# A change to a kernel

A Trainium2 kernel in raw Bass. Each change is traced through the code before it is run; then its result is given, and at the end why.

## The inputs

From the reference program:

~~~python
kernel_name = 'mk_prb_d1_jaxref_r2_24aaca'
_drawn_inputs = setup_inputs
def setup_inputs(seed: int=0):
    np.random.seed(seed)
    _w = jnp.asarray
    def _L0_attn_setup():
        import jax, jax.numpy as jnp
        import numpy as np
        EMB = 512
        HEADS = 16
        HEAD_DIM = EMB // HEADS
        key = jax.random.key(seed)
        ks = jax.random.split(key, 5)
        B, N = (2, 1024)
        x = jax.random.normal(ks[0], (B, N, EMB), dtype=jnp.float32)
        lim_qkv = 1.0 / np.sqrt(EMB)
        qkv_w = jax.random.uniform(ks[1], (3 * EMB, EMB), minval=-lim_qkv, maxval=lim_qkv, dtype=jnp.float32)
        qkv_b = jax.random.uniform(ks[2], (3 * EMB,), minval=-lim_qkv, maxval=lim_qkv, dtype=jnp.float32)
        proj_w = jax.random.uniform(ks[3], (EMB, EMB), minval=-lim_qkv, maxval=lim_qkv, dtype=jnp.float32)
        proj_b = jax.random.uniform(ks[4], (EMB,), minval=-lim_qkv, maxval=lim_qkv, dtype=jnp.float32)
        return {'x': x, 'qkv_w': qkv_w, 'qkv_b': qkv_b, 'proj_w': proj_w, 'proj_b': proj_b}
    _L0_attn_in = _L0_attn_setup()
    def _L0_ffn_setup():
        import jax, jax.numpy as jnp
        import numpy as np
        TOP_K = 2
        key = jax.random.key(seed)
        ks = jax.random.split(key, 6)
        B, S, D, E = (8, 2048, 512, 8)
        s = 1.0 / np.sqrt(D)
        return {'x': jax.random.normal(ks[0], (B, S, D), dtype=jnp.float32), 'Wr': jax.random.normal(ks[1], (D, E), dtype=jnp.float32) * s, 'br': jnp.zeros((E,), dtype=jnp.float32), 'W1': jax.random.normal(ks[2], (E, D, D), dtype=jnp.float32) * s, 'b1': jnp.zeros((E, D), dtype=jnp.float32), 'W2': jax.random.normal(ks[3], (E, D, D), dtype=jnp.float32) * s, 'b2': jnp.zeros((E, D), dtype=jnp.float32)}
    _L0_ffn_in = _L0_ffn_setup()
    _d = {'L0_attn_x': _L0_attn_in['x'], 'L0_attn_qkv_w': _L0_attn_in['qkv_w'], 'L0_attn_qkv_b': _L0_attn_in['qkv_b'], 'L0_attn_proj_w': _L0_attn_in['proj_w'], 'L0_attn_proj_b': _L0_attn_in['proj_b'], 'L0_ffn_Wr': _L0_ffn_in['Wr'], 'L0_ffn_br': _L0_ffn_in['br'], 'L0_ffn_W1': _L0_ffn_in['W1'], 'L0_ffn_b1': _L0_ffn_in['b1'], 'L0_ffn_W2': _L0_ffn_in['W2'], 'L0_ffn_b2': _L0_ffn_in['b2']}
    _x0 = _d['L0_attn_x']
    _d['L0_attn_x'] = jax.random.normal(jax.random.fold_in(jax.random.key(seed), 1), (4, 2048, 512), dtype=_x0.dtype)
    del _x0
    return _d
def setup_inputs(seed=0):
    import zlib
    import numpy as np
    out = dict(_drawn_inputs(seed))
    spreads = {'L0_ffn_br': (0.0, 0.1), 'L0_ffn_b1': (0.0, 0.1), 'L0_ffn_b2': (0.0, 0.1)}
    factors = {'L0_attn_qkv_w': 3.531, 'L0_attn_qkv_b': 4.175, 'L0_attn_proj_b': 3.037}
    for name, (base, spread) in spreads.items():
        noise = np.random.default_rng([zlib.crc32(name.encode()), seed]).standard_normal(out[name].shape)
        drawn = base * np.exp(spread * noise) if base else spread * noise
        out[name] = jnp.asarray(drawn.astype(out[name].dtype))
    for name, factor in factors.items():
        out[name] = (out[name] * factor).astype(out[name].dtype)
    return out
~~~

## The kernel

This version passes the check below. Parts that the changes do not touch are left out, as marked.

~~~python
import concourse.bass as bass
from concourse import mybir
from collections import namedtuple
from contextlib import ExitStack
F32 = mybir.dt.float32
F32R = mybir.dt.float32r
U32 = mybir.dt.uint32
ALU = mybir.AluOpType
ACT = mybir.ActivationFunctionType
AX = mybir.AxisListType
P = 128
B, N, C = 4, 2048, 512
H, D = 16, 32
E = 8
EPS = 1e-5
SCALE = float(D) ** -0.5
CC = C // P
TOK = 512
NCH = N // TOK
TT = TOK // P
HQ = H // 4
NQ = B * HQ
KT = N // P
def since(base, count):
    return max(base + count, 0) if isinstance(base, int) else base + count
Front = namedtuple("Front", "at space ident ident_ok ones unit_max row_max shift head_ld q_ld unit_ready bank_read max_done rows_ready "
                            "shift_done shift_ld ones_ok")
def next_place(nc):
    return -(-nc.sbuf_base // 32) * 32
def front_keys(front):
    return front.space[0:3 * D + 1, 0:4 * N].rearrange("p (h n) -> p h n", n=N)
def front_queries(front, qc):
    at = 4 * N + qc * 4 * TOK
    return front.space[0:3 * D + 1, at:at + 4 * TOK].rearrange("p (h n) -> p h n", n=TOK)
def dense_stage(nc, front, x, x0, wqkvT, qk_bT, v_b, wr, br, w1, b1T, w2, b2, proj_b, qh_d, ql_d, kh_d, kl_d, v_d, y_d):
    NW = 3 * C
    WP = 2 * C
    ORDER = ["qk"] * 8 + ["v"] * 4 + ["h", "h", "t"] * 4
    PER = {k: ORDER.count(k) for k in ("qk", "v", "h", "t")}
    ctx = ExitStack()
    with ctx:
        def sb(name, shape, dt):
            return ctx.enter_context(nc.sbuf_tensor(name, shape, dt))
        def sem(name):
            return ctx.enter_context(nc.semaphore(name))
        wq_flat = [front.space[:, i * CC * NW:(i + 1) * CC * NW] for i in range(2)]
        wq_hi, wq_lo = (w.rearrange("p (c n) -> p c n", n=NW) for w in wq_flat)
# ... lines 48 to 54 stand in the diff
        h_hi = sb("h_hi", [P, 2, TOK], F32R)
        h_lo = sb("h_lo", [P, 2, TOK], F32R)
        qk_hi = sb("qk_hi", [P, 2, TOK], F32R)
        qk_lo = sb("qk_lo", [P, 2, TOK], F32R)
        v_out = sb("v_out", [P, 2, C], F32)
        y_out = sb("y_out", [P, 2, C], F32)
        x_res = sb("x_res", [P, 2, C], F32)
        v_bias = sb("v_bias", [P, C], F32)
        p_bias = sb("p_bias", [P, C], F32)
        y_bias = sb("y_bias", [P, C], F32)
        qk_bias = sb("qk_bias", [P, 8], F32)
        b1_sb = sb("b1_sb", [P, 2, CC], F32)
        ident, ident_ok = front.ident, front.ident_ok
# ... lines 68 to 77 left out
        br_sb = sb("br_sb", [B, E], F32)
        score = sb("score", [B, E], F32)
        top = sb("top", [B, E], F32)
        top_i = sb("top_i", [B, E], U32)
# ... lines 82 to 87 stand in the diff
        stage_ld = [sem(f"stage_ld{i}") for i in range(2)]
        flat_ld = [sem(f"flat_ld{i}") for i in range(3)]
        w_hi_done, w_lo_done = sem("w_hi_done"), sem("w_lo_done")
        x_ld = [sem(f"x_ld{i}") for i in range(TT)]
        ln_step, var_summed, var_ready, rstd_done, ln_done = sem("ln_step"), sem("var_summed"), sem("var_ready"), sem("rstd_done"), sem("ln_done")
        ready = {k: sem(f"{k}_ready") for k in ("qk", "v", "h", "t")}
        t_hi, t_lo = sem("t_hi"), sem("t_lo")
        qk_hi_done, qk_lo_done = sem("qk_hi_done"), sem("qk_lo_done")
        v_done, gelu_done, h_hi_done, h_lo_done, h_used = (
            sem(n) for n in ("v_done", "gelu_done", "h_hi_done", "h_lo_done", "h_used"))
        emptied = {"qk": qk_lo_done, "v": v_done, "h": gelu_done, "t": t_lo}
        o_ready, y_added, y_done = sem("o_ready"), sem("y_added"), sem("y_done")
        qk_st = [sem(f"qk_st{i}") for i in range(2)]
        v_st = [sem(f"v_st{i}") for i in range(2)]
        y_st = [sem(f"y_st{i}") for i in range(2)]
        res_ld = [sem(f"res_ld{i}") for i in range(2)]
        b1_ld, bias_half, bias_done = sem("b1_ld"), sem("bias_half"), sem("bias_done")
        NPRE = CC * NW // WP
        NEXP = 2 * 2 * CC * C // WP
# ... lines 107 to 129 left out
                return o_ready, b * NCH * TT + i * TT
            return h_used, since(b * NCH * 7, i * 7 + max(j - 1, 0))
        def bank_of_t(n):
            return n if n < TT else (8 + 4 + 3 * (n % TT) + 2) % 4
# ... lines 134 to 144 stand in the diff
                sp.dma_start(x0_sb, x0).then_inc(x0_ld, 16)
                for t in range(TT):
                    sp.dma_start(xt[:, t, :], x[t * P:(t + 1) * P, :]).then_inc(x_ld[t], 16)
                sp.dma_start(wr_sb[:, :, :], wr.rearrange("(c p) e -> p c e", p=P)).then_inc(const_ld, 16)
# ... lines 149 to 159 left out
                for t in range(TT):
                    sp.wait_ge(ready["t"], t + 1)
                    sp.dma_start(xt[:, t, :], x[TOK + t * P:TOK + (t + 1) * P, :]).then_inc(x_ld[t], 16)
# ... lines 163 to 165 left out
                def load_piece(b, pick, m):
                    e, mat, c2 = m // 4, m // 2 % 2, m % 2
                    sp.wait_ge(w_lo_done, b * NEXP + NPRE + m - 1)
                    src = (w1, w2)[mat][bass.ds(pick[e], 1), c2 * 2 * P:(c2 + 1) * 2 * P, :]
                    sp.dma_start(stage[:, m % 2, :].rearrange("p (c n) -> p c n", n=C),
# ... lines 171 to 176 stand in the diff
                        sp.wait_ge(qk_st[i], B * NCH * 4 * 32)
                    for qc in range(2):
# ... lines 179 to 185 stand in the diff
                def turn(b, last):
                    def load_first_bias(pick):
                        sp.wait_ge(gelu_done, b * NCH * PER["h"])
                        for e in range(2):
                            sp.dma_start(b1_sb[:, e, :], b1T[bass.ds(pick[e], 1), :, :].rearrange("a p c -> (a p) c")).then_inc(b1_ld, 16)
                    def load_second_bias(pick):
                        sp.wait_ge(y_added, b * NCH * TT)
                        for e in range(2):
# ... lines 194 to 199 stand in the diff
                            sp.wait_ge(qk_lo_done, b * NCH * 8 + i * 8 + m + 1)
                            sp.dma_start(hi_d[bass.ds(b * HQ + m % 4, 1), :, dst].rearrange("a p n -> (a p) n"),
                                         qk_hi[:, m % 2, :].bitcast(F32)).then_inc(qk_st[m % 2], 16)
                            sp.dma_start(lo_d[bass.ds(b * HQ + m % 4, 1), :, dst].rearrange("a p n -> (a p) n"),
                                         qk_lo[:, m % 2, :].bitcast(F32)).then_inc(qk_st[m % 2], 16)
# ... lines 205 to 211 left out
                        for t in range(TT):
                            sp.wait_ge(v_done, b * NCH * TT + i * TT + t + 1)
# ... lines 214 to 223 left out
                        if not (last and i >= NCH - 2):
                            for t in range(TT):
                                sp.wait_ge(ready["t"], b * NCH * TT + i * TT + TT + t + 1)
                                sp.dma_start(xt[:, t, :], x[bass.ds(tok + 2 * TOK + t * P, P), :]).then_inc(x_ld[t], 16)
# ... lines 228 to 236 left out
                        for t in range(TT):
                            if i == 0 and t < 2:
                                sp.wait_ge(bias_half, b + 1)
                            else:
                                sp.wait_ge(y_added, b * NCH * TT + i * TT + t - 1)
# ... lines 242 to 251 left out
                sp.dma_start(front_queries(front, 0)[3 * D:3 * D + 1, :, :].bitcast(F32), front.shift[:, :].bitcast(F32)).then_inc(front.shift_ld, 16)
                for i in range(2):
                    sp.wait_ge(qk_st[i], B * NCH * 4 * 32)
# ... lines 255 to 257 left out
            def _(pool):
                pool.memset(ident[:, :], 0.0).then_inc(zeroed, 1)
                pool.wait_ge(zeroed, 1)
                pool.affine_select(out=ident[:, :], in_=ident[:, :], compare_op=ALU.not_equal, fill=1.0, base=0,
                                   pattern=[[-1, P]], channel_multiplier=1).then_inc(ident_ok, 1)
                def inverse_deviation(rows, cols, count):
                    pool.wait_ge(var_ready, count)
                    pool.tensor_tensor(rstd[0:rows, 0:cols], var_eps[0:rows, 0:cols], minus_half[0:rows, 0:cols],
# ... lines 266 to 271 left out
                def turn(b, last):
                    for i in range(NCH):
                        if not (last and i == NCH - 1):
                            inverse_deviation(P, TT, b * NCH + i + 3)
                        for j in range(8):
# ... lines 277 to 281 left out
                            if last and i == NCH - 1 and 2 <= j < 6:
                                pool.wait_ge(ready["v"], B * NCH * TT)
                                pool.wait_ge(h_lo_done, b * NCH * 8 + n + 1)
                                pool.memset(front_keys(front)[3 * D:3 * D + 1, j - 2, :].bitcast(F32), 1.0).then_inc(front.ones_ok, 1)
                                pool.wait_ge(front.ones_ok, j)
                        for t in range(TT):
# ... lines 288 to 290 left out
                            pool.wait_ge(y_added, b * NCH * TT + n + 1)
# ... lines 292 to 295 left out
            def _(act):
                def transposed_hi(b, n, s, t):
                    act.wait_ge(ready["t"], b * NCH * TT + n + 1)
                    act.activation(xnT_hi[:, s, :, t * P:(t + 1) * P],
                                   rot[bank_of_t(n)][:, :].rearrange("p (c n) -> p c n", n=P), ACT.Copy).then_inc(t_hi, 1)
                def expert(b, m):
                    act.wait_ge(stage_ld[m % 2], 16 * (2 if m % 2 else 1) + 16 * (NEXP // 2 * b + m // 2 + 1))
                    if not is_first(b):
                        if m < 2:
                            act.wait_ge(ready["h"], b * NCH * 8 - 4)
                        elif m < 4:
                            act.wait_ge(h_used, b * NCH * 7 - 3)
                        elif m < 6:
                            act.wait_ge(ready["h"], b * NCH * 8)
# ... lines 310 to 313 left out
                for k in range(NPRE):
# ... lines 315 to 318 left out
                    act.activation(wq_hi[:, :, k * PW:(k + 1) * PW], pre_place[k], ACT.Copy).then_inc(w_hi_done, 1)
                def turn(b, last):
                    for i in range(NCH):
                        for m in range(8):
                            n = i * 8 + m
                            act.wait_ge(ready["qk"], b * NCH * 8 + n + 1)
                            if n == 0:
                                act.wait_ge(const_ld, 80)
                            act.wait_ge(qk_st[m % 2], since(b * NCH * 4 * 32, (n // 2) * 32))
                            act.activation(qk_hi[:, m % 2, :], rot[m % 4][:, :], ACT.Identity,
# ... lines 329 to 333 left out
                        for j in range(8):
# ... lines 335 to 337 left out
                            act.wait_ge(ready["h"], b * NCH * 8 + n + 1)
                            act.wait_ge(h_lo_done, since(b * NCH * 8, n - 1))
                            act.activation(h_f[:, j % 2, :], rot[bank_of_h(j, last and i == NCH - 1)][:, :], ACT.Gelu,
                                           bias=b1_sb[:, j // 4, j % 4:j % 4 + 1]).then_inc(gelu_done, 1)
# ... lines 342 to 351 left out
                act.wait_ge(front.rows_ready, 1)
                act.activation(front.shift[:, :], rot[0][0:4 * TT, 0:P], ACT.Copy, scale=-1.0).then_inc(front.shift_done, 1)
            @block.vector
            def _(dve):
                dve.wait_ge(x0_ld, 16)
                def combine(rows, cols, stepped, count):
                    r, c = slice(0, rows), slice(0, cols)
# ... lines 359 to 363 left out
                    dve.scalar_tensor_tensor(out=mean_gap[r, c], in0=mean_gap[r, c], scalar=C / 4.0, in1=mean_gap[r, c],
# ... lines 365 to 369 left out
                    dve.tensor_scalar(var_eps[r, c], var_eps[r, c], 1.0 / C, EPS, ALU.mult, ALU.add).then_inc(var_ready, 1)
# ... lines 371 to 384 left out
                def transposed_lo(b, n, s, t):
                    dve.wait_ge(t_hi, b * NCH * TT + n + 1)
                    dst = slice(t * P, (t + 1) * P)
                    dve.tensor_tensor(xnT_lo[:, s, :, dst], rot[bank_of_t(n)][:, :].rearrange("p (c n) -> p c n", n=P),
                                      xnT_hi[:, s, :, dst].bitcast(F32), ALU.subtract).then_inc(t_lo, 1)
# ... lines 390 to 396 stand in the diff
                                             scalar=0.5 if m // 2 % 2 else 1.0,
                                             in1=we_flat[0][:, m * WP:(m + 1) * WP].bitcast(F32),
                                             op0=ALU.mult, op1=ALU.subtract).then_inc(w_lo_done, 1)
# ... lines 400 to 407 left out
                dve.tensor_copy(x0T[:, :, :], rot[0][:, 0:CC * B].rearrange("p (c b) -> p c b", b=B)).then_inc(x0_sbd, 1)
                for t in range(TT):
                    norm_apply(0, 0, t)
                for k in range(NPRE):
# ... lines 412 to 415 left out
                    dve.tensor_tensor(wq_lo[:, :, k * PW:(k + 1) * PW], pre_place[k],
                                      wq_hi[:, :, k * PW:(k + 1) * PW].bitcast(F32), ALU.subtract).then_inc(w_lo_done, 1)
                    if k == 2:
                        dve.wait_ge(x0_sc, 1)
                        dve.wait_ge(const_ld, 80)
                        dve.tensor_tensor(score[:, :], acc[0][0:B, 0:E], br_sb[:, :], ALU.add).then_inc(x0_step, 1)
# ... lines 422 to 433 left out
                def turn(b, last):
                    for i in range(NCH):
                        for m in range(8):
                            n = i * 8 + m
                            dve.wait_ge(qk_hi_done, b * NCH * 8 + n + 1)
                            dve.wait_ge(qk_st[m % 2], since(b * NCH * 4 * 32, (n // 2) * 32))
                            dve.scalar_tensor_tensor(out=qk_lo[:, m % 2, :], in0=rot[m % 4][:, :], scalar=qk_bias[:, m:m + 1],
                                                     in1=qk_hi[:, m % 2, :].bitcast(F32), op0=ALU.add,
                                                     op1=ALU.subtract).then_inc(qk_lo_done, 1)
                            if i == 0 and is_first(b) and m in FIRST_M:
# ... lines 444 to 449 stand in the diff
                                elif m == 5:
                                    norm_combine(b, i + 1)
                                elif m >= 6:
                                    norm_apply(b, i + 1, 2 * (m - 6))
                                    norm_apply(b, i + 1, 2 * (m - 6) + 1)
                        for t in range(TT):
                            n = i * TT + t
# ... lines 457 to 462 stand in the diff
                            if end:
                                units(first_unit(j), UNITS[j][0])
                            dve.wait_ge(gelu_done, b * NCH * 8 + n + 1)
                            dve.wait_ge(*used_hidden(b, i, j))
# ... lines 467 to 472 stand in the diff
                                expert_lo(b, FIRST_J[j])
                            if i == 0 and not is_first(b) and j in LATE_J:
                                expert_lo(b, LATE_J[j])
# ... lines 476 to 479 left out
                        for t in range(TT):
                            n = i * TT + t
                            dve.wait_ge(o_ready, b * NCH * TT + n + 1)
                            dve.wait_ge(res_ld[t % 2], b * (NCH * TT // 2 + 1) * 16 + (n // 2 + 2) * 16)
# ... lines 484 to 495 stand in the diff
            def _(pe):
                pe.wait_ge(ident_ok, 1)
                pe.wait_ge(x0_norm, 1)
                for c in range(CC):
                    last_op = pe.transpose(rot[0][:, c * B:(c + 1) * B], x0_sb[:, c * P:(c + 1) * P], ident[0:B, 0:B])
                last_op.then_inc(x0_tr, 1)
                pe.wait_ge(x0_sbd, 1)
                def transpose_tile(b, n, t):
                    pe.wait_ge(ln_done, b * NCH * TT + n + 1)
                    for c in range(CC):
                        op = pe.transpose(rot[bank_of_t(n)][:, c * P:(c + 1) * P], xt[:, t, c * P:(c + 1) * P], ident[:, :])
                    op.then_inc(ready["t"], 1)
                def split_product(out, pairs, start, stop):
                    for k, ((lh, ll), (rh, rl)) in enumerate(pairs):
                        pe.matmul(out, lh, rh, start=start and k == 0, stop=False)
                        pe.matmul(out, lh, rl, start=False, stop=False)
                        op = pe.matmul(out, ll, rh, start=False, stop=stop and k == len(pairs) - 1)
                    return op
                for t in range(TT):
                    transpose_tile(0, t, t)
                pe.wait_ge(const_ld, 80)
                for c in range(CC):
                    last_op = pe.matmul(acc[0][0:B, 0:E], x0T[:, c, :], wr_sb[:, c, :], start=(c == 0), stop=(c == CC - 1))
# ... lines 519 to 534 stand in the diff
                        if j < 8:
                            if j < 2:
                                pe.wait_ge(v_done, B * NCH * TT - 3 + j)
                            else:
                                pe.wait_ge(gelu_done, B * NCH * 8 - 8 + j - 1)
                            e, cols = j // 4, slice(j % 4 * P, (j % 4 + 1) * P)
                            for c in range(CC):
                                op = split_product(rot[bank_of_h(j, True)][:, :], [((we_hi[:, e, 0, c, cols], we_lo[:, e, 0, c, cols]),
                                                                                    (xnT_hi[:, s, c, :], xnT_lo[:, s, c, :]))], c == 0, c == CC - 1)
                                if UNITS[j][0]:
                                    unit(n + c)
                            op.then_inc(ready["h"], 1)
                        n += UNITS[j][0]
                        if j > 0:
# ... lines 549 to 557 stand in the diff
                                                   k == 0, k == 7)
                                if k == 7:
                                    op.then_inc(o_ready, 1)
                                elif t == TT - 1:
# ... lines 562 to 574 stand in the diff
                        pe.wait_ge(t_hi, b * NCH * TT + (i + 1) * TT)
                        pe.wait_ge(t_lo, b * NCH * TT + (i + 1) * TT)
                        u = 0
                        for m in range(8):
                            if i == 0 and is_first(b):
                                pe.wait_ge(w_lo_done, m * P // PW + 1)
# ... lines 581 to 596 stand in the diff
                            continue
                        for j in range(9):
                            if j < 8:
                                if i == 0:
                                    pe.wait_ge(w_lo_done, b * NEXP + NPRE + j // 4 * 4 + 2)
                                pe.wait_ge(*used_bank(b, i, u, last))
                                e, cols = j // 4, slice(j % 4 * P, (j % 4 + 1) * P)
                                split_product(rot[u % 4][:, :], [((we_hi[:, e, 0, c, cols], we_lo[:, e, 0, c, cols]), (xnT_hi[:, s, c, :], xnT_lo[:, s, c, :]))
                                                                 for c in range(CC)], True, True).then_inc(ready["h"], 1)
# ... lines 606 to 611 left out
                            if j > 0:
# ... lines 613 to 617 left out
                                for t in range(TT):
                                    if k == 0 and i == 0 and is_first(b):
                                        pe.wait_ge(x0_step, 1)
                                    if k == 0:
                                        pe.wait_ge(y_added, since(b * NCH * TT, i * TT + t + 1 - TT))
                                    rows = slice(t * P, (t + 1) * P)
                                    op = split_product(acc[t][:, :], [((h_hi[:, k % 2, rows], h_lo[:, k % 2, rows]),
# ... lines 625 to 632 left out
def attention_stage(nc, front, qh_d, ql_d, kh_d, kl_d, v_d, inv_d, o_d, proj_wT, y_d, out):
    R = 3 * D
    QC = N // TOK
    UN = 4 * TT * (N // 512)
    NP = KT // 2
    QR = 4 * TOK // P
# ... lines 639 to 651 left out
    with ctx:
        def sb(name, shape, dt):
            return ctx.enter_context(nc.sbuf_tensor(name, shape, dt))
        def sem(name):
            return ctx.enter_context(nc.semaphore(name))
        keys1_at = next_place(nc)
        keys1 = sb("k_x1", [P, 4, N], F32R)
        queries_at = next_place(nc)
        queries = [sb(f"q_x{i}", [P, 4, TOK], F32R) for i in range(2, QC)]
        k_x = [front_keys(front), keys1[0:R + 1, :, :]]
        q_x = [front_queries(front, i) for i in range(2)] + [q[0:R + 1, :, :] for q in queries]
        v_sb = [sb(f"v_sb{i}", [P, KT, P], F32) for i in range(2)]
        p_sb = sb("p_sb", [P, SLOTS, 4, TOK], F32)
        p_pair = sb("p_pair", [P, 4, 4, TOK], F32)
        ident, ones, unit_max, row_max, shift = front.ident, front.ones, front.unit_max, front.row_max, front.shift
        o_raw = sb("o_raw", [P, TOK], F32)
        sum_raw = sb("sum_raw", [P, TOK], F32)
        o_inv = sb("o_inv", [P, TOK], F32)
        sum_t = sb("sum_t", [P, QR], F32)
        inv_t = sb("inv_t", [P, QR], F32)
        st_ps = [ctx.enter_context(nc.psum_tensor(f"st_ps{i}", [P, TOK], F32)) for i in range(SB)]
        mx_ps = [ctx.enter_context(nc.psum_tensor(f"mx_ps{i}", [P, 512], F32)) for i in range(RING)]
        o_ps = ctx.enter_context(nc.psum_tensor("o_ps", [P, TOK], F32))
        def old_keys(piece):
            return front.space[:, piece * CC * TOK:(piece + 1) * CC * TOK].rearrange("p (c n) -> p c n", n=TOK)
        def unrounded(name, at):
            return nc.alloc_sbuf_tensor_at(name, [P, CC, TOK], F32, offset=at)[:, :, :]
        piece = CC * TOK * 4
# ... lines 680 to 688 left out
        w_ld, w_hi_done, w_lo_done = sem("w_ld"), sem("w_hi_done_c"), sem("w_lo_done_c")
        first_ld, first_hi, last_joined = sem("first_ld"), sem("first_hi"), sem("last_joined")
        o_ld = [sem(f"o_ld{i}") for i in range(NCH)]
        y_ld = [sem(f"y_ld{i}") for i in range(NCH)]
        out_st = [sem(f"out_st{i}") for i in range(NCH)]
        hi_done, lo_done, prod_done, out_added = sem("hi_done"), sem("lo_done"), sem("prod_done"), sem("out_added")
        k_ld = [sem(f"k_ld{i}") for i in range(2)]
        q_ld = front.q_ld
        v_ld = [sem(f"v_ld{i}") for i in range(2)]
        shift_ld, o_st = front.shift_ld, sem("o_st")
        ones_ok, unit_ready, bank_read, max_done = front.ones_ok, front.unit_ready, front.bank_read, front.max_done
        st_ready, rows_ready = sem("st_ready"), front.rows_ready
        pv_done, sum_done = sem("pv_done"), sem("sum_done")
        exp_done, o_copied, shift_done = sem("exp_done"), sem("o_copied"), front.shift_done
        inv_done, o_done = sem("inv_done"), sem("o_done")
        pair_done, joined = sem("pair_done"), sem("joined")
        sum_ld, inv_st, inv_ld = sem("sum_ld"), sem("inv_st"), sem("inv_ld")
# ... lines 706 to 710 left out
        FIRST = sum(s.count("U") for s in STEPS[AHEAD:])
        PARTS_AT = [at for _, _, _, at in PARTS]
        FILLS = [(j, i, step) for j in range(NP) for i, step in enumerate(STEPS[j]) if step in "UTZ"]
        PLACE = {(j, i): p for p, (j, i, _) in enumerate(FILLS)}
        PLACES = -(-len(FILLS) // RING) * RING
        TURNED = [p for p, (_, _, step) in enumerate(FILLS) if step == "T"][0]
        UNIT_PLACE = [p for p, (j, _, step) in enumerate(FILLS) if step == "U" and j >= AHEAD]
# ... lines 718 to 759 left out
        with nc.Block() as block:
            @block.sync
            def _(sp):
                def load_keys(it, u, h, part):
                    sp.dma_start(k_x[u][part * D:(part + 1) * D, h, :].bitcast(F32),
                                 (kh_d, kh_d, kl_d)[part][it, h * D:(h + 1) * D, :]).then_inc(k_ld[u], 16)
# ... lines 766 to 768 left out
                def load_query_part(it, qc, part):
                    src = (qh_d, ql_d, qh_d)[part]
                    sp.dma_start(q_x[qc][part * D:(part + 1) * D, :, :].bitcast(F32),
                                 src[it, :, qc * TOK:(qc + 1) * TOK].rearrange("(h d) n -> d h n", d=D)).then_inc(q_ld[qc], 16)
# ... lines 773 to 779 left out
                def spread_sums(read):
                    sp.wait_ge(bank_read, read)
                    sp.dma_start(sum_t[:, :], sum_raw[0:P:D, :]).then_inc(sum_ld, 16)
# ... lines 783 to 785 left out
                def spread_inverse(count):
# ... lines 787 to 789 left out
                    for h in range(4):
                        sp.dma_start(o_inv[h * D:(h + 1) * D, :], inv_d[h, :].partition_broadcast(D)).then_inc(inv_ld, 16)
# ... lines 792 to 800 left out
                def turn(L, first, last):
                    for g in range(G):
                        u, qc = g // QC, g % QC
# ... lines 804 to 817 left out
                        def load_out(part, score):
                            sp.wait_ge(st_ready, L * G * SK + g * SK + score)
                            rows = slice(part * P, (part + 1) * P)
                            if qc == 0:
                                sp.dma_start(w_f[:, part, :], proj_wT[rows, :]).then_inc(w_ld, 16)
                            elif qc == 1:
                                sp.dma_start(o_first[:, part, :], o_d[part, :, 0:TOK]).then_inc(first_ld, 16)
                            elif qc == 2:
                                sp.wait_ge(pv_done, (L * G + QC) * KT)
                                sp.dma_start(y_in[0][:, part, :], y_d[rows, :]).then_inc(y_ld[0], 16)
                            else:
                                sp.dma_start(o_in[1][:, part, :], o_d[part, :, TOK:2 * TOK]).then_inc(o_ld[1], 16)
# ... lines 830 to 850 left out
                def load_o(b, i):
                    sp.dma_start(o_in[i], o_d[bass.ds(b * HQ, HQ), :, i * TOK:(i + 1) * TOK].rearrange("q p n -> p q n")).then_inc(o_ld[i], 16)
                def load_y(b, i):
                    sp.dma_start(y_in[i], y_d[bass.ds(b * N + i * TOK, TOK), :].rearrange("(t p) n -> p t n", p=P)).then_inc(y_ld[i], 16)
                def store_out(b, i):
                    sp.wait_ge(out_added, b * NCH * TT + (i + 1) * TT)
                    sp.dma_start(out[bass.ds(b * N + i * TOK, TOK), :].rearrange("(t p) n -> p t n", p=P), y_in[i]).then_inc(out_st[i], 16)
# ... lines 858 to 955 left out
            def _(act):
                def turn_shift(count):
                    act.wait_ge(rows_ready, count)
# ... lines 959 to 1007 left out
            def _(dve):
                def unit(base, n):
                    dve.wait_ge(unit_ready, base + n + 1)
                    dve.reduce_max(unit_max[:, n // 4, n % 4:n % 4 + 1], mx_ps[UNIT_PLACE[n] % RING][:, :], AX.X).then_inc(bank_read, 1)
                def rows(count, read):
                    dve.wait_ge(bank_read, read)
                    dve.wait_ge(rows_ready, count - 1)
                    dve.reduce_max(row_max[:, :], unit_max[:, :, :], AX.X).then_inc(max_done, 1)
                def gather(groups, at, place, read):
                    dve.wait_ge(sum_done, groups * NS + PARTS_BY[at])
                    if at == PARTS_AT[0]:
                        if not (isinstance(groups, int) and groups == 0):
                            dve.wait_ge(sum_ld, groups * 16)
                        dve.tensor_copy(sum_raw[:, :], mx_ps[place % RING][:, :]).then_inc(bank_read, 1)
                    else:
                        dve.wait_ge(bank_read, read)
                        dve.tensor_tensor(sum_raw[:, :], mx_ps[place % RING][:, :], sum_raw[:, :], ALU.add).then_inc(bank_read, 1)
# ... lines 1025 to 1091 left out
                def turn(L, first, last):
                    for g in range(G):
                        for j in range(NP):
# ... lines 1095 to 1100 left out
                            units = 0
                            for i, step in enumerate(STEPS[j]):
                                if step == "U":
                                    n, units = unit_at(j, i), units + 1
                                    if not (last and g + ahead >= G):
                                        if n == 0:
                                            dve.wait_ge(max_done, L * G + g + 2)
# ... lines 1108 to 1150 left out
            def _(pe):
                def emptied(L, g, place, first, last):
                    if place - RING == TURNED:
                        pe.wait_ge(shift_done, L * G + g + 2)
                    elif not (first and reads(g, place - RING, first, last) == 0):
                        pe.wait_ge(bank_read, read_count(L, g, place - RING, first, last))
                def unit(n, u, qc):
                    h, t, kc = n // (4 * TT), n // 4 % TT, n % 4
                    pe.matmul(mx_ps[UNIT_PLACE[n] % RING][:, :], q_x[qc][0:R, h, t * P:(t + 1) * P], k_x[u][0:R, h, kc * 512:(kc + 1) * 512],
                              start=True, stop=True).then_inc(unit_ready, 1)
# ... lines 1161 to 1163 left out
                def values(L, n, u, kt):
                    pe.wait_ge(exp_done, L * G * SK + 4 * n + 4)
                    for h in range(4):
                        rows = slice(h * D, (h + 1) * D)
# ... lines 1168 to 1182 left out
                def out_product(i, t, n, bank):
                    c, rows = n // 3, slice(t * P, (t + 1) * P)
# ... lines 1185 to 1206 left out
                def turn(L, first, last):
                    for g in range(G):
                        u, qc = g // QC, g % QC
# ... lines 1210 to 1288 left out
def block_kernel(nc, x, qkv_wT, qk_bT, v_b, proj_wT, proj_b, wr, br, w1, b1T, w2, b2, out):
    def scratch(name, shape):
        return nc.dram_tensor(name, shape, F32, kind="Internal").ap()
    qh_d, ql_d, kh_d, kl_d, o_d = (scratch(n, (NQ, P, N)) for n in ("q_hi_d", "q_lo_d", "k_hi_d", "k_lo_d", "o_d"))
# ... lines 1293 to 1298 left out
    with ctx:
        front = Front(at=next_place(nc),
                      space=ctx.enter_context(nc.sbuf_tensor("front", [P, 4 * N + 2 * 4 * TOK], F32R)),
                      ident=ctx.enter_context(nc.sbuf_tensor("ident", [P, P], F32)),
                      ident_ok=ctx.enter_context(nc.semaphore("ident_ok")),
                      unit_max=ctx.enter_context(nc.sbuf_tensor("unit_max", [P, 4 * TT, N // 512], F32)),
                      row_max=ctx.enter_context(nc.sbuf_tensor("row_max", [P, 4 * TT], F32)),
                      ones=ctx.enter_context(nc.sbuf_tensor("ones", [P, D], F32)),
                      shift=ctx.enter_context(nc.sbuf_tensor("shift", [4 * TT, P], F32R)),
                      rows_ready=ctx.enter_context(nc.semaphore("rows_ready")),
                      shift_done=ctx.enter_context(nc.semaphore("shift_done")),
                      shift_ld=ctx.enter_context(nc.semaphore("shift_ld")),
                      head_ld=[ctx.enter_context(nc.semaphore(f"head_ld{i}")) for i in range(4)],
                      q_ld=[ctx.enter_context(nc.semaphore(f"q_ld{i}")) for i in range(N // TOK)],
                      unit_ready=ctx.enter_context(nc.semaphore("unit_ready")),
                      bank_read=ctx.enter_context(nc.semaphore("bank_read")),
                      max_done=ctx.enter_context(nc.semaphore("max_done")),
                      ones_ok=ctx.enter_context(nc.semaphore("ones_ok")))
# ... lines 1317 to 1345 left out
~~~

## The check

Each version is built for the chip and then run in the instruction-level simulator with its race detector on. The run must end, and the outputs must be finite and agree with the reference within bounds. A version can fail by a data race, a semaphore race, a deadlock, NaN or inf, wrong values, a read of memory that it has not written, or a refusal by the build. The simulator fills memory that was never written with NaN and refuses most reads of bytes that still belong to an earlier tile.

## Change 1, to the kernel above

~~~diff
--- before.py
+++ after.py
@@ -48,7 +48,9 @@
         we_hi = sb("we_hi", [P, 2, 2, CC, C], F32R)
         we_lo = sb("we_lo", [P, 2, 2, CC, C], F32R)
         stage = sb("stage", [P, 2, WP], F32)
+        xt_at = next_place(nc)
         xt = sb("xt", [P, TT, C], F32)
+        old_xt = nc.alloc_sbuf_tensor_at("old_xt", [P, N], F32R, offset=xt_at)
         xnT_hi = sb("xnT_hi", [P, 2, CC, TOK], F32R)
         xnT_lo = sb("xnT_lo", [P, 2, CC, TOK], F32R)
         h_f = sb("h_f", [P, 2, TOK], F32)
@@ -82,6 +84,7 @@
         top_row = sb("top_row", [1, B * E], U32)
         rot = [ctx.enter_context(nc.psum_tensor(f"rot{i}", [P, 512], F32)) for i in range(4)]
         acc = [ctx.enter_context(nc.psum_tensor(f"acc{i}", [P, 512], F32)) for i in range(TT)]
+        early_ld = [sem(f"early_ld{i}") for i in range(3)]
         const_ld, x0_ld, row_ld, zeroed = (sem(n) for n in ("const_ld", "x0_ld", "row_ld", "zeroed"))
         x0_norm, x0_tr, x0_sbd, x0_sc, x0_step, x0_top = (
             sem(n) for n in ("x0_norm", "x0_tr", "x0_sbd", "x0_sc", "x0_step", "x0_top"))
@@ -134,11 +137,21 @@
         def bank_of_h(j, end):
             return j % 2 if end else (8 + 4 + 3 * (j // 2) + j % 2) % 4
         UN = 4 * TT * (N // 512)
-        UNITS = [(0, 0)] * 3 + [(4, 8)] * 5 + [(0, 4)]
+        EARLY_HEADS = 2
+        EARLY_UNITS = EARLY_HEADS * UN // 4
+        UNITS_OF = [0] * 2 + [4] * 6 + [2] * 4
         AHEAD_UNITS = 16
-        assert sum(sum(u) for u in UNITS) == UN
+        UNITS = [(0, 0)] * 3 + [(2, 6)] * 5 + [(0, 8)]
+        TURN_AT = 8
+        assert sum(UNITS_OF) == EARLY_UNITS and sum(sum(u) for u in UNITS) == UN - EARLY_UNITS + AHEAD_UNITS
         def first_unit(j):
-            return sum(sum(u) for u in UNITS[:j])
+            return EARLY_UNITS + sum(sum(u) for u in UNITS[:j])
+        def unit_bank(n):
+            return acc[n % 4] if n < EARLY_UNITS else rot[2 + n % 2]
+        assert first_unit(TURN_AT - 1) == UN
+        free = NCH % 2
+        early_q = xnT_lo[0:3 * D, free, :, :]
+        early_k = [xnT_hi[0:3 * D, free, :, :].rearrange("p c n -> p (c n)"), old_xt[0:3 * D, :]]
         with nc.Block() as block:
             @block.sync
             def _(sp):
@@ -171,6 +184,17 @@
                                  src.rearrange("a (c p) n -> (a p) c n", p=P)).then_inc(stage_ld[m % 2], 16)
                 for m in range(2):
                     load_piece(0, picked(0), m)
+                def load_early():
+                    for i in range(2):
+                        sp.wait_ge(qk_st[i], 16 * 4 * 32)
+                    sp.wait_ge(ready["h"], B * NCH * 8 - 8)
+                    sp.wait_ge(ready["t"], B * NCH * TT)
+                    for part, src in enumerate((qh_d, ql_d, qh_d)):
+                        sp.dma_start(early_q[part * D:(part + 1) * D, :, :].bitcast(F32),
+                                     src[0, :, 0:TOK].rearrange("(h d) n -> d h n", d=D)).then_inc(early_ld[2], 16)
+                    for h in range(EARLY_HEADS):
+                        for part, src in enumerate((kh_d, kh_d, kl_d)):
+                            sp.dma_start(early_k[h][part * D:(part + 1) * D, :].bitcast(F32), src[0, h * D:(h + 1) * D, :]).then_inc(early_ld[h], 16)
                 def load_front():
                     sp.wait_ge(ready["v"], B * NCH * TT)
                     for i in range(2):
@@ -179,7 +203,7 @@
                         for part, src in enumerate((qh_d, ql_d, qh_d)):
                             sp.dma_start(front_queries(front, qc)[part * D:(part + 1) * D, :, :].bitcast(F32),
                                          src[0, :, qc * TOK:(qc + 1) * TOK].rearrange("(h d) n -> d h n", d=D)).then_inc(front.q_ld[qc], 16)
-                        for h in range(2 * qc, 2 * qc + 2):
+                        for h in range(EARLY_HEADS * (1 - qc), EARLY_HEADS * (1 - qc) + 2):
                             for part, src in enumerate((kh_d, kh_d, kl_d)):
                                 sp.dma_start(front_keys(front)[part * D:(part + 1) * D, h, :].bitcast(F32),
                                              src[0, h * D:(h + 1) * D, :]).then_inc(front.head_ld[h], 16)
@@ -194,6 +218,8 @@
                             sp.dma_start(x_res[:, e, :], b2[bass.ds(pick[e], 1), :].rearrange("a n -> (a n)").partition_broadcast(P)).then_inc(res_ld[e], 16)
                     for i in range(NCH):
                         tok = b * N + i * TOK
+                        if last and i == NCH - 1:
+                            load_early()
                         for m in range(8):
                             hi_d, lo_d = ((qh_d, ql_d), (kh_d, kl_d))[m // 4]
                             dst = slice(i * TOK, (i + 1) * TOK)
@@ -390,7 +416,7 @@
                 def units(start, count):
                     for n in range(start, start + count):
                         dve.wait_ge(front.unit_ready, n + 1)
-                        dve.reduce_max(front.unit_max[:, n % UN // 4, n % 4:n % 4 + 1], rot[2 + n % 2][:, :], AX.X).then_inc(front.bank_read, 1)
+                        dve.reduce_max(front.unit_max[:, n % UN // 4, n % 4:n % 4 + 1], unit_bank(n)[:, :], AX.X).then_inc(front.bank_read, 1)
                 def expert_lo(b, m):
                     dve.wait_ge(w_hi_done, NEXP * b + NPRE + m + 1)
                     dve.scalar_tensor_tensor(out=we_flat[1][:, m * WP:(m + 1) * WP], in0=stage[:, m % 2, :],
@@ -444,6 +470,8 @@
                                 expert_lo(b, FIRST_M[m])
                             if i == 0 and not is_first(b) and m in LATE_M:
                                 expert_lo(b, LATE_M[m])
+                            if last and i == NCH - 1:
+                                units(sum(UNITS_OF[:m]), UNITS_OF[m])
                             if not (last and i == NCH - 1):
                                 if 1 <= m < 5:
                                     norm_stats(b, i + 1, m - 1)
@@ -457,6 +485,8 @@
                             dve.wait_ge(ready["v"], b * NCH * TT + n + 1)
                             dve.wait_ge(v_st[t % 2], since(b * NCH * TT // 2 * 16, (n // 2) * 16))
                             dve.tensor_tensor(v_out[:, t % 2, :], rot[t % 4][:, :], v_bias[:, :], ALU.add).then_inc(v_done, 1)
+                            if last and i == NCH - 1:
+                                units(sum(UNITS_OF[:8 + t]), UNITS_OF[8 + t])
                         end = last and i == NCH - 1
                         for j in range(8):
                             n = i * 8 + j
@@ -467,6 +497,10 @@
                             dve.tensor_copy(h_hi[:, j % 2, :], h_f[:, j % 2, :]).then_inc(h_hi_done, 1)
                             if end:
                                 units(first_unit(j) + UNITS[j][0], UNITS[j][1])
+                            if end and j == TURN_AT - 2:
+                                dve.wait_ge(front.bank_read, UN)
+                                dve.reduce_max(front.row_max[:, :], front.unit_max[:, :, :], AX.X).then_inc(front.max_done, 1)
+                                dve.wait_ge(front.max_done, 1)
                             if j % 2 and not (last and i == NCH - 1):
                                 transposed_lo(b, i * TT + TT + j // 2, (i + 1) % 2, j // 2)
                             if i == 0 and is_first(b) and j in FIRST_J:
@@ -484,12 +518,7 @@
                             dve.wait_ge(y_st[t % 2], since(b * NCH * TT // 2 * 16, (n // 2) * 16))
                             dve.tensor_tensor(y_out[:, t % 2, :], acc[t][:, :], x_res[:, t % 2, :], ALU.add).then_inc(y_added, 1)
                             if end:
-                                units(first_unit(8) + t, 1)
-                        if end:
-                            dve.wait_ge(front.bank_read, UN)
-                            dve.reduce_max(front.row_max[:, :], front.unit_max[:, :, :], AX.X).then_inc(front.max_done, 1)
-                            dve.wait_ge(front.max_done, 1)
-                            units(UN, AHEAD_UNITS)
+                                units(first_unit(8) + UNITS[8][1] // TT * t, UNITS[8][1] // TT)
                 for b in range(B):
                     turn(b, b == B - 1)
             @block.tensor
@@ -519,16 +548,35 @@
                 last_op.then_inc(x0_sc, 1)
                 def unit(n):
                     qc, h, t, kc = n // UN, n % UN // (4 * TT), n // 4 % TT, n % 4
-                    if n % UN == 0:
+                    early = n < EARLY_UNITS
+                    if n == 0:
+                        pe.wait_ge(early_ld[2], 48)
+                    if n == EARLY_UNITS or n == UN:
                         pe.wait_ge(front.q_ld[qc], 48)
                     if n % (4 * TT) == 0:
-                        pe.wait_ge(front.head_ld[h], 48)
-                    if n < 2:
-                        pe.wait_ge(v_done, B * NCH * TT - 1 + n)
+                        pe.wait_ge(early_ld[h] if early else front.head_ld[h], 48)
+                    if n < 4:
+                        pe.wait_ge(y_added, B * NCH * TT - 2 * TT + n + 1)
+                    elif early:
+                        pe.wait_ge(front.bank_read, n - 3)
+                    elif n < EARLY_UNITS + 2:
+                        pe.wait_ge(v_done, B * NCH * TT - 1 + n - EARLY_UNITS)
                     else:
                         pe.wait_ge(front.bank_read, n - 1)
-                    pe.matmul(rot[2 + n % 2][:, :], front_queries(front, qc)[0:3 * D, h, t * P:(t + 1) * P],
-                              front_keys(front)[0:3 * D, h, kc * 512:(kc + 1) * 512], start=True, stop=True).then_inc(front.unit_ready, 1)
+                    queries = early_q if early else front_queries(front, qc)
+                    keys = early_k[h] if early else front_keys(front)[0:3 * D, h, :]
+                    pe.matmul(unit_bank(n)[:, :], queries[0:3 * D, h, t * P:(t + 1) * P], keys[:, kc * 512:(kc + 1) * 512],
+                              start=True, stop=True).then_inc(front.unit_ready, 1)
+                def with_units(out, pairs, u):
+                    n = sum(UNITS_OF[:u])
+                    for c in range(CC):
+                        op = split_product(out, pairs[c:c + 1], c == 0, c == CC - 1)
+                        if c < CC - 1:
+                            for k in range(UNITS_OF[u] * c // CC, UNITS_OF[u] * (c + 1) // CC):
+                                unit(n + k)
+                    for k in range(UNITS_OF[u] * (CC - 1) // CC, UNITS_OF[u]):
+                        unit(n + k)
+                    return op
                 def last_hidden(s):
                     for j in range(9):
                         n = first_unit(j)
@@ -549,9 +597,13 @@
                             k = j - 1
                             pe.wait_ge(h_hi_done, B * NCH * 8 - 8 + k + 1)
                             pe.wait_ge(h_lo_done, B * NCH * 8 - 8 + k + 1)
+                            if j == TURN_AT:
+                                pe.wait_ge(front.max_done, 1)
+                                pe.wait_ge(gelu_done, B * NCH * 8 - 1)
+                                pe.transpose(rot[0][0:4 * TT, 0:P], front.row_max[:, :], ident[:, :]).then_inc(front.rows_ready, 1)
                             for t in range(TT):
-                                if k == 0:
-                                    pe.wait_ge(y_added, B * NCH * TT - 2 * TT + t + 1)
+                                if k == 0 and t == 0:
+                                    pe.wait_ge(front.bank_read, EARLY_UNITS)
                                 rows = slice(t * P, (t + 1) * P)
                                 op = split_product(acc[t][:, :], [((h_hi[:, k % 2, rows], h_lo[:, k % 2, rows]),
                                                                    (we_hi[:, k // 4, 1, k % 4, :], we_lo[:, k // 4, 1, k % 4, :]))],
@@ -562,13 +614,8 @@
                                     op.then_inc(h_used, 1)
                                 for m in range(UNITS[j][1] * t // TT, UNITS[j][1] * (t + 1) // TT):
                                     unit(n + m)
-                    for n in range(UN, UN + 2):
-                        unit(n)
-                    pe.wait_ge(front.max_done, 1)
-                    pe.wait_ge(gelu_done, B * NCH * 8 - 1)
-                    pe.transpose(rot[0][0:4 * TT, 0:P], front.row_max[:, :], ident[:, :]).then_inc(front.rows_ready, 1)
-                    for n in range(UN + 2, UN + AHEAD_UNITS):
-                        unit(n)
+                    for h in range(4):
+                        pe.wait_ge(front.head_ld[h], 48)
                 def turn(b, last):
                     for i in range(NCH):
                         s = i % 2
@@ -581,16 +628,22 @@
                             if m > 0:
                                 pe.wait_ge(*used_bank(b, i, u, last))
                             cols = slice(m * P, (m + 1) * P)
-                            split_product(rot[u % 4][:, :], [((wq_hi[:, c, cols], wq_lo[:, c, cols]), (xnT_hi[:, s, c, :], xnT_lo[:, s, c, :]))
-                                                             for c in range(CC)], True, True).then_inc(ready["qk"], 1)
+                            pairs = [((wq_hi[:, c, cols], wq_lo[:, c, cols]), (xnT_hi[:, s, c, :], xnT_lo[:, s, c, :])) for c in range(CC)]
+                            if last and i == NCH - 1:
+                                with_units(rot[u % 4][:, :], pairs, u).then_inc(ready["qk"], 1)
+                            else:
+                                split_product(rot[u % 4][:, :], pairs, True, True).then_inc(ready["qk"], 1)
                             u += 1
                         if i == 0 and is_first(b):
                             pe.wait_ge(w_lo_done, NPRE)
                         for t in range(TT):
                             pe.wait_ge(*used_bank(b, i, u, last))
                             rows = slice(t * P, (t + 1) * P)
-                            split_product(rot[u % 4][:, :], [((xnT_hi[:, s, c, rows], xnT_lo[:, s, c, rows]), (wq_hi[:, c, 2 * C:], wq_lo[:, c, 2 * C:]))
-                                                             for c in range(CC)], True, True).then_inc(ready["v"], 1)
+                            pairs = [((xnT_hi[:, s, c, rows], xnT_lo[:, s, c, rows]), (wq_hi[:, c, 2 * C:], wq_lo[:, c, 2 * C:])) for c in range(CC)]
+                            if last and i == NCH - 1:
+                                with_units(rot[u % 4][:, :], pairs, u).then_inc(ready["v"], 1)
+                            else:
+                                split_product(rot[u % 4][:, :], pairs, True, True).then_inc(ready["v"], 1)
                             u += 1
                         if last and i == NCH - 1:
                             last_hidden(s)
~~~

### Trace

1. The diff, hunk by hunk.
 - 48: `old_xt`, an alias [P, N] F32R over `xt`.
 - 82: semaphores `early_ld[0..2]`.
 - 134: `UNITS_OF`, `UNITS`, `TURN_AT`, `unit_bank`, `early_q`, `early_k`.
 - 171: `load_early` on the sync queue (SP).
 - 179: head order in `load_front`.
 - 194: `load_early()` called at the last chunk, before its m loop.
 - 390: `units` reads `unit_bank(n)`.
 - 444, 457: early units on VectorE after each qk and v piece.
 - 467, 484: row maximum moved to j = 6; tail units spread over t.
 - 519: `unit` waits and operands; `with_units`.
 - 549, 562: transpose at `j == TURN_AT`; acc wait replaced by `bank_read`; final units replaced by `head_ld` waits.
 - 581: the last chunk uses `with_units`.

2. Constants. N = 2048 and TOK = 512 give NCH = 4; TT = 4; B = 4. UN = 4·4·4 = 64, EARLY_UNITS = 2·64/4 = 32. `UNITS_OF` sums to 0 + 24 + 8 = 32. `UNITS` sums to 5·8 + 8 = 48 = 64 − 32 + 16. `first_unit(7)` = 32 + 4·8 = 64. All three assertions hold.

3. Does the alias fit? `xt` is 4·512·4 = 8192 bytes per partition and `old_xt` is 2048·4 = 8192. It starts at `next_place(nc)`, taken just before `xt`. Each `early_k` view is 2048 columns: 4·512 from `xnT_hi` slot 0, and `old_xt`. The sizes agree.

4. Are those bytes free when `load_early` writes? `free` = 0, and the last chunk i = 3 uses slot 1. Slot 0 was last read by the products of chunk 14 (counting chunks 0..15 over all batches). `sp.wait_ge(ready["h"], B * NCH * 8 - 8)` is 120, the last hidden product of chunk 14, after its qk and v products in TensorE order. For `xt`, `ready["t"]` ≥ 64 is the last of 16·4 transposes. Both regions are closed by those waits.

5. Is the DRAM source ready, and can the wait for it be met? `load_early` begins with
 `sp.wait_ge(qk_st[i], 16 * 4 * 32)`, i.e. 2048 for each parity. The increments are the two stores per m, `.then_inc(qk_st[m % 2], 16)` for hi and again for lo.
 - First trip: chunk 0, m = 0 adds 32 to `qk_st[0]`, m = 1 adds 32 to `qk_st[1]`. After m = 7 each holds 4·32 = 128.
 - Middle: after batch 0 each holds 4·128 = 512.
 - ScalarE counts alike: `since(b * NCH * 4 * 32, (n // 2) * 32)` expects 512 at the start of batch 1.
 - Before b = 3, i = 3: 15 chunks, 15·128 = 1920.
 - After b = 3, i = 3: 16·128 = 2048.
 The required 2048 therefore includes the stores of chunk 15. It is the same number as `B * NCH * 4 * 32`, which the final drain and `load_front` wait for.

6. Where do chunk 15's stores stand relative to this wait? The call is
 `if last and i == NCH - 1: load_early()`, directly followed by `for m in range(8):`, whose body issues the `hi_d` and `lo_d` stores by `sp.dma_start`. They are on the same SP stream, after the wait. A wait on the issuing sequencer happens before later instructions of that sequencer are issued, so no store of chunk 15 can leave until `qk_st[0]` reaches 2048. The last 128 can come only from those stores.

7. Could some other increment supply the missing 128? The printed increments of `qk_st` are the two in this loop. Lines 205-211 are left out, but the printed thresholds settle the rate: ScalarE and VectorE count 32 per pair of pieces for their double buffer, and an additional increment per chunk would break the rate of 4·32 used at every batch base. An extra 128 before chunk 15 would also put the chunk 15 waits out of step. The count stays at 1920.

8. What happens to the other engines? In chunk 15 (n = 24 + m, batch base 1536), ScalarE needs 1536 + 12·32 = 1920 for m = 0 and 1, which is met. For m = 2 and 3 it needs 1952, which requires the stores of m = 0 and 1, so ScalarE stops. TensorE meets `pe.wait_ge(early_ld[2], 48)` at unit 0, inside the product of m = 2; the loads that raise it are behind the stuck SP wait. TensorE stops, then VectorE at `unit_ready` or `qk_hi_done`. Nothing is left to raise `qk_st`.

9. The remaining places, early units. Units 0..3 take acc[0..3] after `y_added` 57..60, the four additions of chunk 14. Unit n from 4 to 31 waits `bank_read` n − 3, the read of unit n − 4 in the same bank. VectorE reads units 0..3 after qk piece 2, as TensorE writes them. `then_inc` in `with_units` attaches to the last product matmul rather than to a unit. This order is sound by itself.

10. Handover to the front. Unit 32 and 33 write rot[2], rot[3] after `v_done` 63 and 64. Unit 32 has h = 2, and `load_front` now loads heads 2, 3 with qc = 0, so `head_ld[2]` fits; unit 64 has h = 0 and waits `head_ld[0]`. The new output products wait `bank_read` ≥ 32 before overwriting acc[0]. That replaces the removed `y_added` wait, since the units waited for all four additions.

11. Row maximum. VectorE at j = 6 has read up to `first_unit(6)` + 8 = 56 + 8 = 64 units and waits `bank_read` ≥ 64. Units from 64 rewrite `unit_max` only after `max_done`. The transpose into rot[0] waits `gelu_done` ≥ 127, the reader of hidden piece j = 6 in rot[0]. No fault here. The matmul operands remain F32R, and the transpose reads SBUF F32 as before the move.

12. Weighing. The aliases, the banks and the row maximum are ordered by printed lines. The wait of step 5 asks for the full final count of the stores before the SP stream issues its last 128 per semaphore, on every schedule. No race or wrong value is met earlier, since the early data is never loaded. The forecast is a deadlock at the last chunk.

Verdict before the run: it deadlocks (chance of passing: 3 in 100).

### Result

The version deadlocked.

~~~text
DeadlockException: Deadlock detected!
simulate(): machine quiescent with 5 timeline(s) still parked — deadlock:
  Core 0: SP waits for an instruction of its own.
  The program has branches, so an instruction said to be still to come may never run.
  Core 0: SP is stuck at I-1271 (EventSemaphore, just before kernel.py:193): qk_st0 (Sem161) is 1920 and must be >= 2048. SP I-1283 (DMACopy, kernel.py:227) would add 16, but comes 11 instructions after this wait, on the same engine; 7 more instructions would add to it.
  Core 0: PL is stuck at I-1888 (EventSemaphore, just before kernel.py:306): h_hi_done (Sem155) is 120 and must be >= 121. DVE I-4840 (TensorCopy, kernel.py:497) would add 1, but comes 53 instructions after I-4745, where DVE is stuck; 7 more instructions would add to it.
  Core 0: ACT is stuck at I-2900 (EventSemaphore, just before kernel.py:354): qk_ready (Sem145) is 122 and must be >= 123. PE I-11150 (Matmult, kernel.py:541) would add 1, but comes 12 instructions after I-11136, where PE is stuck; 5 more instructions would add to it.
  Core 0: DVE is stuck at I-4745 (EventSemaphore, just before kernel.py:466): qk_hi_done (Sem151) is 122 and must be >= 123. ACT I-2901 (Activation, kernel.py:354) would add 1, but comes 1 instruction after I-2900, where ACT is stuck; 5 more instructions would add to it.
  Core 0: PE is stuck at I-11136 (EventSemaphore, just before kernel.py:568): early_ld2 (Sem118) is 0 and must be >= 48. SP I-1273 (DMACopy, kernel.py:193) would add 16, but comes 2 instructions after I-1271, where SP is stuck; 2 more instructions would add to it.
~~~

## Trying a fix

Steps 5 to 7 found it: SP stands in `load_early` with `qk_st0` at 1920 of 2048, and its 8 missing increments of 16 are chunk 15's own stores, issued later on SP. The wait must count only the 15 earlier chunks.

~~~diff
--- before.py
+++ after.py
@@ -187,5 +187,5 @@
                 def load_early():
                     for i in range(2):
-                        sp.wait_ge(qk_st[i], 16 * 4 * 32)
+                        sp.wait_ge(qk_st[i], (B * NCH - 1) * 4 * 32)
                     sp.wait_ge(ready["h"], B * NCH * 8 - 8)
                     sp.wait_ge(ready["t"], B * NCH * TT)
~~~

Both waits now need 15 · 128 = 1920, which the message shows `qk_st0` reaching. That covers every store of batch 0, the only source of the early loads, and chunk 15's increments follow the wait on SP. The waits in `load_front` rightly stay at 2048. The remaining risk is a second fault in the early units or bank handover, which the deadlock kept from running; steps 9 to 11 and the printed counts speak against one. Chance of passing: 89 in 100.

The patched version failed with a data race.

~~~text
PsumBankConflict: PSUM bank conflict (core 0): DVE READ(rot2) and the earlier PE WRITE(rot2) both use PSUM bank 2, partitions 0-31, and nothing orders them: the earlier instruction is PE instruction #5560 and engine DVE is only synchronized with PE instructions through #5555. Two engines may not access one 2048-byte PSUM bank within the same 32-partition quadrant at the same time, reads included and whether or not their bytes overlap (here partitions 0-127 on PE and 0-127 on DVE): the bank is one single-ported RAM per partition and the hardware does not arbitrate. On trn2 the NEFF runs to completion and NRT reports TRAINIUM_NC_ERROR_TYPE_PSUM_COLLISION (NRT_EXEC_COMPLETED_WITH_ERR, code 1004), a colliding read can return corrupted data and a colliding Activation or DVE write is mostly dropped; measured for every pairing of a PE write, an Activation read or write and a DVE read or write in one block, clean across quadrants and across banks. Order the two with a semaphore wait, or put them on different banks. (neuron-cc's scheduler fences such pairs, in a pass concourse does not run; T
~~~

### A second try, on top of the first

The first fault is gone: the run now reaches `last_hidden`, and the race is a second fault that the deadlock hid. PE matmuls and transposes number 5304 before chunk 15, then 120 for qk, 56 for v and 60 up to j = 3. There each of the four c steps runs `unit(n + c)`, so PE #5552 is unit 34 and #5555 the last hidden product. The change set `UNITS[3]` to (2, 6), so `n` grows by only 2 and the output loop issues unit 34 again, as #5560, into rot[2]. Its wait, `bank_read` 33, allows it while VectorE reads the first unit 34. The same overrun recurs at j = 4 to 7. The hidden product must issue exactly `UNITS[j][0]` units; spreading them over c, as the output loop does over t, keeps the change's numbering and sums.

~~~diff
--- before.py
+++ after.py
@@ -590,6 +590,6 @@
                                 op = split_product(rot[bank_of_h(j, True)][:, :], [((we_hi[:, e, 0, c, cols], we_lo[:, e, 0, c, cols]),
                                                                                     (xnT_hi[:, s, c, :], xnT_lo[:, s, c, :]))], c == 0, c == CC - 1)
-                                if UNITS[j][0]:
-                                    unit(n + c)
+                                for m in range(UNITS[j][0] * c // CC, UNITS[j][0] * (c + 1) // CC):
+                                    unit(n + m)
                             op.then_inc(ready["h"], 1)
                         n += UNITS[j][0]
~~~

At j = 3 to 7 the hidden product now issues two units, after c = 1 and c = 3, and the output loop six. PE thus issues units 32 to 79 once each, in the order in which VectorE reads them, so `unit_ready` and `bank_read` name the right unit again and end at 80. The new range adds no wait. A remaining risk is a third fault in the `row_max` move or the handover to the attention stage, partly in left-out lines. Chance of passing: 88 in 100.

The patched version passed the check.

The run confirms both patches together; the patched version was not run on a chip. They cure both faults and keep the early units. The wait for 1920 orders more than needed: the early loads read index 0 only, so batch 0's stores, 512, would do. The first forecast's "the printed counts speak against one" is false: `unit(n + c)` made four units where `UNITS[j][0]` counted two.

## Why change 1 failed

A wait cannot be met by increments issued later on its own queue; the code and the message give this rule. Before the change the 2048 wait for these stores stood only in `load_front` and the final drain, and nothing on SP waited for chunk 15's stores ahead of issuing them. A chip would hang too, since the Trainium skill says a DMA's semaphore wait is held on the issuing sequencer before dispatch.

The second rule: a bank wait derived from a unit's number protects the bank only if each number is issued once, in order. From 34 on, unit n waits for `bank_read` n − 1, which counts the read of unit n − 2 but not that of an earlier unit n. Before the change `unit(n + c)` was sound, because `UNITS[j][0]` was 4, the value of CC, wherever it was not 0. The Trainium skill states that such a collision on one bank and quadrant raises an error on the chip and can corrupt the read.

The trace in hindsight. The forecast of a deadlock was right. Steps 5 and 6 decided it, and the printed 1920 settles step 7, which leaned on left-out lines. Step 8 is false in "For m = 2 and 3 it needs 1952 ... so ScalarE stops": ScalarE waits on `ready["qk"]` first and stopped there. Its open choice for VectorE is `qk_hi_done`.

Steps 10 and 11 missed the second fault, which the first try's run showed. Over j = 3 to 8 the code gives TensorE 58 units where VectorE reads 48. Step 11 is therefore false in "No fault here": the 64th unit that TensorE issues, which VectorE's 64th read is meant to take as unit 63, is unit 57, so `unit_ready` no longer shows units 58 to 63 written before the row maximum. Step 12 is therefore also false where it says that the banks and the row maximum are ordered by printed lines. The `range` form in the patched version removes this.

To carry over. When a load is moved ahead of stores on the same queue, recount its semaphore threshold against the increments issued before that point. When an entry of a work table changes, check each loop that assumed its old size, as `unit(n + c)` assumed four.
